# A change to a kernel

A Trainium2 kernel in Tile. Each change is traced through the code before it is run; then its result is given, and at the end why.

## The inputs

From the reference program:

~~~python
kernel_name = 'mk_adj_seq_d4_adj_256_b119c5'
~~~

The reference program's inputs, by name, type and shape:

~~~text
x: float32 [3327, 256]
adj: int32 [3327, 3327]
L0_gnn_Wt: float32 [64, 256]
L0_gnn_bt: float32 [64]
L0_gnn_Wa: float32 [1, 64]
L0_gnn_ba: float32 [1]
L0_gnn_Wp: float32 [256, 64]
L0_gnn_bp: float32 [256]
L0_gnn_gamma: float32 [256]
L0_gnn_beta: float32 [256]
L1_gnn_w_qkv: float32 [256, 768]
L1_gnn_w_proj: float32 [256, 256]
L1_gnn_b_proj: float32 [256]
L1_gnn_w1: float32 [256, 1024]
L1_gnn_b1: float32 [1024]
L1_gnn_w2: float32 [1024, 256]
L1_gnn_b2: float32 [256]
L1_gnn_g1: float32 [256]
L1_gnn_be1: float32 [256]
L1_gnn_g2: float32 [256]
L1_gnn_be2: float32 [256]
L2_gnn_w_qkv: float32 [256, 768]
L2_gnn_w_proj: float32 [256, 256]
L2_gnn_b_proj: float32 [256]
L2_gnn_w1: float32 [256, 1024]
L2_gnn_b1: float32 [1024]
L2_gnn_w2: float32 [1024, 256]
L2_gnn_b2: float32 [256]
L2_gnn_g1: float32 [256]
L2_gnn_be1: float32 [256]
L2_gnn_g2: float32 [256]
L2_gnn_be2: float32 [256]
L3_gnn_w_qkv: float32 [256, 768]
L3_gnn_w_proj: float32 [256, 256]
L3_gnn_b_proj: float32 [256]
L3_gnn_w1: float32 [256, 1024]
L3_gnn_b1: float32 [1024]
L3_gnn_w2: float32 [1024, 256]
L3_gnn_b2: float32 [256]
L3_gnn_g1: float32 [256]
L3_gnn_be1: float32 [256]
L3_gnn_g2: float32 [256]
L3_gnn_be2: float32 [256]
~~~

## The kernel

This version passes the check below. Parts that the changes do not touch are left out, as marked.

~~~python
from contextlib import ExitStack
import concourse.bass as bass
import concourse.tile as tile
from concourse import mybir
from concourse.masks import make_identity
from concourse._compat import with_exitstack
FP = mybir.dt.float32
BF = mybir.dt.bfloat16
I32 = mybir.dt.int32
AF = mybir.ActivationFunctionType
ALU = mybir.AluOpType
AX = mybir.AxisListType
PSUM = bass.MemoryType.PSUM
DRAM = bass.MemoryType.DRAM
P = 128
N = 3327
D = 256
HEADS = 8
HD = D // HEADS
FF = 1024
# ... lines 21 to 26 left out
NB = (N + P - 1) // P
# ... lines 28 to 31 left out
TB = 4
U32 = mybir.dt.uint32
CAPS = [40, 24, 22, 21, 20, 20, 19, 19, 18, 18, 17, 17, 17,
        16, 16, 15, 15, 15, 14, 14, 13, 13, 12, 12, 11, 10]
LMAX = CAPS[0]
# ... lines 37 to 42 left out
NBUF = 10
CB = 4
FAR = 2.0 ** 100
@with_exitstack
def general_path(ctx: ExitStack, tc: tile.TileContext, ins, out: bass.AP):
    nc = tc.nc
    const = ctx.enter_context(tc.tile_pool(name="const", bufs=1))
    dram = ctx.enter_context(tc.tile_pool(name="dram", bufs=1, space=DRAM))
    ps_big = ctx.enter_context(tc.tile_pool(name="ps_big", bufs=2, space=PSUM))
    ps_tr = ctx.enter_context(tc.tile_pool(name="ps_tr", bufs=2, space=PSUM))
    ps_acc = ctx.enter_context(tc.tile_pool(name="ps_acc", bufs=2, space=PSUM))
    small = ctx.enter_context(tc.tile_pool(name="small", bufs=4))
# ... lines 55 to 77 left out
    with tc.tile_pool(name="l0", bufs=1) as l0, tc.tile_pool(name="l0w", bufs=2) as l0w:
# ... lines 79 to 82 left out
        row = l0.tile([1, 3 * D + 2 * H0 + 1], FP, name="row")
        at = {}
# ... lines 85 to 94 left out
        pt = ps_tr.tile([P, TB, P], FP, tag="tr", name="pt_w")
# ... lines 96 to 100 left out
        def over_partitions(name, n):
            t = l0.tile([P, n], FP, name=f"b_{name}")
            ps = ps_acc.tile([P, D], FP, tag="acc", name=f"pb_{name}")
# ... lines 104 to 112 left out
        for blocks in GROUPS:
            g = blocks[0]
            gr = sum(ROWS[i] for i in blocks)
            pb = ps_big.tile([P, 2, 512], FP, tag="big", name=f"px_{g}")
# ... lines 117 to 123 left out
            for j, i in enumerate(blocks):
                r = ROWS[i]
                ps = ps_acc.tile([P, D], FP, tag="acc", name=f"ph_{i}")
# ... lines 127 to 138 left out
        big = [P, NB, H0]
# ... lines 140 to 147 left out
        for i in range(NB):
# ... lines 149 to 157 left out
            for k0 in range(0, NB, 8):
                ks = list(range(k0, min(k0 + 8, NB)))
                pt = ps_tr.tile([P, 8, P], BF, tag="tr", name=f"ptb_{i}_{k0}")
# ... lines 161 to 204 left out
        for i in range(NB):
            r = ROWS[i]
            pt = ps_tr.tile([P, TB, P], FP, tag="tr", name=f"ptn_{i}")
# ... lines 208 to 210 left out
            ps = ps_acc.tile([P, D], FP, tag="acc", name=f"pp_{i}")
# ... lines 212 to 218 left out
    keep = ctx.enter_context(tc.tile_pool(name="keep", bufs=1))
# ... lines 220 to 223 left out
    work = ctx.enter_context(tc.tile_pool(name="work", bufs=2))
# ... lines 225 to 227 left out
    def load_weights(L):
        w = {}
        def get(name):
            return ins[f"L{L}_gnn_{name}"]
# ... lines 232 to 241 left out
        pt = ps_tr.tile([P, TB, P], FP, tag="tr", name=f"ptc_{L}")
# ... lines 243 to 252 left out
    def qkv(L, w, blocks):
# ... lines 254 to 257 left out
        pb = ps_big.tile([P, 2, 512], FP, tag="big", name=f"pn_{L}_{g}")
# ... lines 259 to 267 left out
        for which, dst in ((0, qT), (1, kT)):
            pq = ps_big.tile([P, 2, 512], FP, tag="big", name=f"pq_{L}_{g}_{which}")
# ... lines 270 to 285 left out
    class Block:
        def __init__(self, L, w, i):
# ... lines 288 to 293 left out
            self.den = small.tile([P, HEADS], FP, tag="den", name=f"den_{self.id}")
        def scores(self, h):
            r, i = self.r, self.i
            p0, c = (h % 4) * HD, h // 4
            S = self.S[h] = scp.tile([P, N], FP, tag="S", name=f"S_{self.id}_{h}")
            part = small.tile([P, len(SCH)], FP, tag="part", name=f"part_{self.id}_{h}")
            for n, (c0, cw) in enumerate(SCH):
                pb = ps_big.tile([P, 2, 512], FP, tag="big", name=f"ps_{self.id}_{h}_{n}")
                pb = pb.rearrange("p a b -> p (a b)")
# ... lines 303 to 315 left out
        def values(self, h):
# ... lines 317 to 319 left out
            S = self.S.pop(h)
            def products(ks, sT):
                for j, k in enumerate(ks):
                    nc.tensor.matmul(self.acc[:r, h * HD:(h + 1) * HD], sT[:ROWS[k], j, :r],
                                     v_sb[:ROWS[k], k, h * HD:(h + 1) * HD],
                                     start=(k == 0), stop=(k == NB - 1))
            before = None
            for n, ks in enumerate(GROUPS):
                pt = ps_tr.tile([P, TB, P], FP, tag="tr", name=f"pt_{self.id}_{h}_{n}")
                for j, k in enumerate(ks):
                    nc.tensor.transpose(pt[:ROWS[k], j, :r], S[:r, k * P:k * P + ROWS[k]],
# ... lines 331 to 333 left out
                for j0, j1, kr in ((0, full, P), (full, len(ks), ROWS[-1])):
                    if j1 > j0:
                        copy = nc.scalar.copy if n % 2 == 0 else nc.vector.tensor_copy
                        copy(sT[:kr, j0:j1, :r], pt[:kr, j0:j1, :r])
# ... lines 338 to 343 left out
        def rest(self):
            return [self.project, self.norm, self.up, self.down]
        def project(self):
            r, w = self.r, self.w
            some = small.tile([P, HEADS], FP, tag="some", name=f"some_{self.id}")
            rec = small.tile([P, HEADS], FP, tag="rec", name=f"rec_{self.id}")
            nc.vector.tensor_scalar(some[:r], self.nmax[:r], -NONE_LEFT, None, ALU.is_lt)
            nc.vector.tensor_mul(rec[:r], self.den[:r], some[:r])
            nc.vector.reciprocal(rec[:r], rec[:r])
            nc.vector.tensor_mul(rec[:r], rec[:r], some[:r])
            o = work.tile([P, HEADS, HD], FP, tag="o", name=f"o_{self.id}")
            nc.vector.tensor_mul(o[:r], self.acc[:r].rearrange("p (h d) -> p h d", d=HD),
                                 rec[:r, :, None].to_broadcast([r, HEADS, HD]))
            o = o.rearrange("p h d -> p (h d)")
            pt = ps_tr.tile([P, TB, P], FP, tag="tr", name=f"pto_{self.id}")
            for c in range(2):
                nc.tensor.transpose(pt[:, c, :r], o[:r, c * P:(c + 1) * P], ident[:r, :r])
            oT = work.tile([P, 2, P], FP, tag="oT", name=f"oT_{self.id}")
            nc.vector.tensor_copy(oT[:, :, :r], pt[:, 0:2, :r])
            ps = ps_acc.tile([P, D], FP, tag="acc", name=f"ppr_{self.id}")
            for c in range(2):
                nc.tensor.matmul(ps[:r], oT[:, c, :r], w["w_proj"][:, c, :],
                                 start=(c == 0), stop=False)
            nc.tensor.matmul(ps[:r], ones[0:1, :r], w["b_proj"], start=False, stop=True)
            xi = x_sb[:r, self.i, :]
            nc.vector.tensor_add(xi, xi, ps[:r])
        def norm(self):
# ... lines 371 to 373 left out
            xn = work.tile([P, D], FP, tag="xn", name=f"xf_{self.id}")
            nc.vector.tensor_scalar(xn, xi, mv[:, 0, 0:1], rs[:, 0:1], ALU.subtract, ALU.mult)
            pt = ps_tr.tile([P, TB, P], FP, tag="tr", name=f"ptf_{self.id}")
            for c in range(2):
                nc.tensor.transpose(pt[:, c, :r], xn[:r, c * P:(c + 1) * P], ident[:r, :r])
            self.fT = work.tile([P, 2, P], FP, tag="fT", name=f"fT_{self.id}")
            norm_T(self.fT, pt, self.w["g2"], self.w["be2"], r)
        def up(self):
            r, w = self.r, self.w
            pb = ps_big.tile([P, 2, 512], FP, tag="big", name=f"pu_{self.id}")
            pb = pb.rearrange("p a (b c) -> p (a b) c", c=P)
            for f in range(FF // P):
                for c in range(2):
                    nc.tensor.matmul(pb[:, f, :r], w["w1"][:, c, f * P:(f + 1) * P],
                                     self.fT[:, c, :r], start=(c == 0), stop=(c == 1))
            self.gT = work.tile([P, FF // P, P], FP, tag="gT", name=f"gT_{self.id}")
            for f in range(FF // P):
                nc.scalar.activation(self.gT[:, f, :r], pb[:, f, :r], AF.Gelu_apprx_tanh,
                                     bias=w["b1"][:, f:f + 1])
        def down(self):
            r, w, i = self.r, self.w, self.i
            ps = ps_acc.tile([P, D], FP, tag="acc", name=f"pd_{self.id}")
            for f in range(FF // P):
                nc.tensor.matmul(ps[:r], self.gT[:, f, :r], w["w2"][:, f, :],
                                 start=(f == 0), stop=False)
            nc.tensor.matmul(ps[:r], ones[0:1, :r], w["b2"], start=False, stop=True)
            xi = x_sb[:r, i, :]
            nc.vector.tensor_add(xi, xi, ps[:r])
            if self.L == LAYERS[-1]:
                nc.sync.dma_start(out[i * P:i * P + r, :], xi)
    for L in LAYERS:
        w = load_weights(L)
        for blocks in GROUPS:
            qkv(L, w, blocks)
        late = []
        before = None
        for i in range(NB):
            b = Block(L, w, i)
            for h in range(HEADS):
                scores = b.scores(h)
                if before is not None:
                    pb, ph = before
                    next(scores)
                    next(scores)
                    for _ in pb.values(ph):
                        next(scores, None)
                    if late:
                        late.pop(0)()
                    if ph == HEADS - 1:
                        late = pb.rest()
# ... lines 424 to 427 left out
        for _ in b.values(h):
# ... lines 429 to 432 left out
def kernel_body(ctx: ExitStack, tc: tile.TileContext, ins, out: bass.AP):
    nc = tc.nc
    keep = ctx.enter_context(tc.tile_pool(name="s_keep", bufs=1))
    dram = ctx.enter_context(tc.tile_pool(name="s_dram", bufs=1, space=DRAM))
# ... lines 437 to 444 left out
def sparse_path(ctx, tc, ins, out, dram, flag):
    nc = tc.nc
    const = ctx.enter_context(tc.tile_pool(name="s_const", bufs=1))
    small = ctx.enter_context(tc.tile_pool(name="s_small", bufs=4))
    ident = const.tile([P, P], FP, name="s_ident")
    make_identity(nc, ident)
    ident_bf = const.tile([P, P], BF, name="s_ident_bf")
# ... lines 452 to 454 left out
    ones_bf = const.tile([P, P], BF, name="s_ones_bf")
    nc.vector.memset(ones_bf, 1.0)
# ... lines 457 to 479 left out
    class Norm:
# ... lines 481 to 493 left out
        def turn(self, j, v, work, pb):
            xn = work.tile([P, D], FP, tag="xn", name=f"xn_{self.name}_{j}")
            nc.scalar.activation(xn, v, AF.Identity, bias=self.nm[:, j:j + 1],
                                 scale=self.rs[:, j:j + 1])
            for c in range(2):
                nc.tensor.transpose(pb[c][:, j * P:(j + 1) * P], xn[:, c * P:(c + 1) * P], ident)
        def out(self, dst, pb, gain, shift):
            n = self.n * P
            for c in range(2):
                nc.scalar.activation(dst[:, c, :n], pb[c][:, :n], AF.Identity,
                                     bias=shift[:, c:c + 1], scale=gain[:, c:c + 1])
    def get(L, name):
        return ins[f"L{L}_gnn_{name}"]
    def gains(L, names, pool, ps, tag):
        cols = pool.tile([16, P], FP, tag="cols", name=f"cols{tag}_{L}")
        o, at = 0, {}
        for name in names:
            n = get(L, name).shape[0] // P
            nc.sync.dma_start(cols[o:o + n, :], get(L, name).rearrange("(c p) -> c p", p=P))
            at[name] = (o, n)
            o += n
        pt = ps(f"ptc{tag}_{L}")
        nc.tensor.transpose(pt[:, :o], cols[:o, :], ident[:o, :o])
        pv = pool.tile([P, 16], FP, tag="pv" + tag, name=f"pv{tag}_{L}")
        nc.scalar.copy(pv[:, :o], pt[:, :o])
        return {k: pv[:, a:a + n] for k, (a, n) in at.items()}
    def load_qkv(L, pool, ps):
        w = pool.tile([P, 2, 3 * D], FP, tag="w_qkv", name=f"s_w_qkv_{L}")
        nc.sync.dma_start(w, get(L, "w_qkv").rearrange("(c p) n -> p c n", p=P))
        return {"w_qkv": w, **gains(L, ("g1", "be1"), pool, ps, "a")}
    with tc.tile_pool(name="a", bufs=1) as a, tc.tile_pool(name="aw", bufs=2) as aw, \
            tc.tile_pool(name="a_tp", bufs=2, space=PSUM) as a_tp, \
            tc.tile_pool(name="a_ps", bufs=3, space=PSUM) as a_ps, \
            tc.tile_pool(name="a_acc", bufs=1, space=PSUM) as a_acc:
        def bank(name):
            return a_ps.tile([P, 512], FP, tag="bank", name=name)
        seg_i = a.tile([P, SEG], I32, name="seg_i")
        nc.gpsimd.iota(seg_i, pattern=[[1, SEG]], base=1, channel_multiplier=0)
        seg1 = a.tile([P, SEG], BF, name="seg1")
# ... lines 533 to 541 left out
        tri = a.tile([P, P], BF, name="tri")
# ... lines 543 to 562 left out
        row = a.tile([1, nrow], FP, name="s_row")
        o = 0
        for name, n in (("gamma", D), ("beta", D), ("bp", D), ("bt", H0), ("Wa", H0), ("ba", 1)):
            src = ins[f"L0_gnn_{name}"]
            nc.sync.dma_start(row[:, o:o + n], src if len(src.shape) == 2 else src[None, :])
# ... lines 568 to 572 left out
        nd = LMAX + 1
        deg = a.tile([P, NB], FP, name="deg")
        nc.vector.memset(deg, 0.0)
        lists = a.tile([P, NB, LMAX], FP, name="lists")
        OH = a.tile([P, NB, nd], BF, name="OH")
        rest_tri = a.tile([P, P], BF, name="rest_tri")
        nc.vector.tensor_sub(rest_tri, ones_bf, tri)
        places = a_acc.tile([P, 512], FP, tag="places", name="places")
        class Block:
            def __init__(self, i):
                self.i, self.r = i, ROWS[i]
            def load(self):
# ... lines 585 to 588 left out
                self.abf = aw.tile([P, PADDED], BF, tag="abf", bufs=3, name=f"s_abf_{i}")
# ... lines 590 to 593 left out
            def turn(self, aT):
                i = self.i
                for k0 in range(0, NB, 7):
                    ks = list(range(k0, min(k0 + 7, NB)))
                    pt = a_tp.tile([P, 8, P], BF, tag="tp", name=f"s_ptb_{i}_{k0}")
                    for m, k in enumerate(ks):
                        nc.tensor.transpose(pt[:, m, :], self.abf[:, k * P:(k + 1) * P], ident_bf)
                    nc.scalar.copy(aT[:, k0:k0 + len(ks), :], pt[:, :len(ks), :])
            def candidates(self):
                i = self.i
                v = aw.tile([P, NSEG, SEG], BF, tag="v", name=f"s_v_{i}")
                nc.vector.tensor_mul(v, self.abf.rearrange("p (s c) -> p s c", c=SEG),
                                     seg1[:, None, :].to_broadcast([P, NSEG, SEG]))
# ... lines 607 to 609 left out
            def list(self):
# ... lines 611 to 615 left out
                for k in range(0, LMAX, 8):
                    top = lists[:, i, k:k + 8]
                    nc.vector.max(out=top, in_=c2)
                    if k + 8 < LMAX:
                        nc.vector.match_replace(out=c2, in_to_replace=top, in_values=c2,
                                                imm_value=0.0)
        def setup():
            wtT = a.tile([P, 2, H0], FP, name="s_wtT")
            S.wpT = a.tile([H0, D], FP, name="s_wpT")
            pt, pt2 = bank("s_pt_w"), bank("s_pt_w2")
            for c in range(2):
                nc.tensor.transpose(pt[:, c * H0:(c + 1) * H0], wt_raw[:, c * P:(c + 1) * P],
                                    ident[:H0, :H0])
                nc.tensor.transpose(pt2[:H0, c * P:(c + 1) * P], wp_raw[:, c, :], ident)
            nc.vector.tensor_copy(wtT, pt[:, :2 * H0].rearrange("p (c h) -> p c h", c=2))
            nc.vector.tensor_copy(S.wpT, pt2[:H0, :D])
            brow = a.tile([P, nrow], FP, name="s_brow")
            for c0 in range(0, nrow, 512):
                cw = min(512, nrow - c0)
                pb = bank(f"s_pb_row_{c0}")
                nc.tensor.matmul(pb[:, :cw], ones[0:1, :], row[:, c0:c0 + cw],
                                 start=True, stop=True)
                nc.scalar.copy(brow[:, c0:c0 + cw], pb[:, :cw])
# ... lines 639 to 645 left out
            def x_turn(g):
                blocks = GROUPS[g]
                xT = aw.tile([P, 2, 512], FP, tag="hT", name=f"s_xT_{g}")
                for c in range(2):
                    pb = bank(f"s_px_{g}_{c}")
                    for j, i in enumerate(blocks):
                        nc.tensor.transpose(pb[:, j * P:(j + 1) * P],
                                            x_sb[:, i, c * P:(c + 1) * P], ident)
                    (nc.vector.tensor_copy if c else nc.scalar.copy)(
                        xT[:, c, :len(blocks) * P], pb[:, :len(blocks) * P])
                turned[g] = xT
            def h_of(g):
                blocks, xT = GROUPS[g], turned.pop(g)
                ph = bank(f"s_ph_{g}").rearrange("p (b h) -> p b h", h=H0)
                for j, i in enumerate(blocks):
# ... lines 661 to 663 left out
                full = [j for j, i in enumerate(blocks) if ROWS[i] == P]
                for j0, j1, r in ((0, len(full), P), (len(full), len(blocks), ROWS[-1])):
                    if j1 > j0:
                        i0 = blocks[j0]
                        nc.vector.tensor_add(
                            h_sb[:r, i0:i0 + j1 - j0, :], ph[:r, j0:j1, :],
                            bt_b[:r, None, :].to_broadcast([r, j1 - j0, H0]))
# ... lines 671 to 675 left out
            hs = S.hs = a.tile([P, NB, 3 * H0 + 1], BF, name="s_hs")
# ... lines 677 to 686 left out
            ph = bank("s_phsum")
# ... lines 688 to 692 left out
            nc.scalar.copy(S.hsum, ph[:, :H0])
            nc.vector.tensor_mul(rest, h_sb, wa_b[:, None, :].to_broadcast([P, NB, H0]))
# ... lines 695 to 698 left out
        class Group:
            def __init__(self, g):
# ... lines 701 to 703 left out
                self.pc = a_acc.tile([P, 512], FP, tag="den", name=f"s_pc_{g}")
# ... lines 705 to 712 left out
            def steps(self):
                return [self.copy, self.back, self.soft, self.mix, self.project, self.add,
                        self.norm, self.norm1, self.turn1, lambda: self.qkv(0),
                        lambda: self.qkv(2), self.store]
            def copy(self):
                g, w = self.g, self.n * P
                self.sa = aw.tile([P, 512], FP, tag="sa", bufs=1, name=f"s_sa_{g}")
                self.sc = aw.tile([H0 + 1, 512], FP, tag="sc", bufs=1, name=f"s_sc_{g}")
                nc.scalar.copy(self.sa[:, :w], self.pa[:, :w])
                nc.scalar.copy(self.sc[:, :w], self.pc[:H0 + 1, :w])
            def back(self):
                g, n, b0 = self.g, self.n, self.blocks[0]
                pb = bank(f"s_pback_{g}").rearrange("p (b d) -> p b d", d=P)
                for j in range(n):
                    nc.tensor.matmul(pb[:, j, :H0 + 1], self.sc[:, j * P:(j + 1) * P],
                                     ident[:H0 + 1, :H0 + 1], start=True, stop=False)
                    nc.tensor.matmul(pb[:, j, :H0], self.sa[:, j * P:(j + 1) * P], S.fold,
                                     start=False, stop=True)
                self.acc = aw.tile([P, 4, H0 + 1], FP, tag="acc", bufs=1, name=f"s_acc_{g}")
                nc.scalar.copy(self.acc[:, :n, :], pb[:, :n, :H0 + 1])
            def soft(self):
                g, n, b0 = self.g, self.n, self.blocks[0]
# ... lines 735 to 737 left out
                sg = S.s[:, b0:b0 + n]
                dg = deg[:, b0:b0 + n]
                nc.vector.tensor_copy(dg, self.acc[:, :n, H0])
                top = sv("top")
                nc.vector.tensor_scalar(top, dg, float(LMAX), None, ALU.min)
                nc.vector.tensor_tensor(OH[:, b0:b0 + n, :],
                                        num[:, None, :nd].to_broadcast([P, n, nd]),
                                        top[:, :, None].to_broadcast([P, n, nd]), ALU.is_equal)
                for j in range(n):
                    i = b0 + j
# ... lines 748 to 771 left out
            def mix(self):
                g, n, b0, acc = self.g, self.n, self.blocks[0], self.acc
                m1, m0, tt = self.m1, self.m0, self.tt
                z = aw.tile([P, 4], FP, tag="s_z", bufs=1, name=f"s_z_{g}")[:, :n]
                nc.vector.tensor_mul(z, deg[:, b0:b0 + n], m1)
# ... lines 777 to 784 left out
                nc.vector.tensor_sub(t3, S.hsum[:, None, :].to_broadcast(shape), acc[:, :n, :H0])
                nc.vector.tensor_mul(t3, t3, m0[:, :, None].to_broadcast(shape))
                nc.vector.tensor_mul(nb, acc[:, :n, :H0], m1[:, :, None].to_broadcast(shape))
                nc.vector.tensor_add(nb, nb, t3)
            def project(self):
                g, n = self.g, self.n
                pt = bank(f"s_ptn_{g}")
                for j in range(n):
                    nc.tensor.transpose(pt[:H0, j * P:(j + 1) * P], self.nb[:, j, :], ident)
                nT = aw.tile([H0, 512], FP, tag="nT", bufs=1, name=f"s_nT_{g}")
                nc.scalar.copy(nT[:, :n * P], pt[:H0, :n * P])
                self.ps = []
                for j0 in range(0, n, 2):
                    ps = bank(f"s_pp_{g}_{j0}").rearrange("p (b d) -> p b d", d=D)
                    for j in range(2):
                        nc.tensor.matmul(ps[:, j, :], ones[0:1, :], row[:, 2 * D:3 * D],
                                         start=True, stop=False)
                        nc.tensor.matmul(ps[:, j, :], nT[:, (j0 + j) * P:(j0 + j + 1) * P], S.wpT,
                                         start=False, stop=True)
                    self.ps.append(ps)
            def add(self):
                b0 = self.blocks[0]
                self.n0 = Norm(self.n, f"l0_{self.g}")
                for k, ps in enumerate(self.ps):
                    xg = x_sb[:, b0 + 2 * k:b0 + 2 * k + 2, :]
                    nc.vector.tensor_add(xg, xg, ps)
                for j, i in enumerate(self.blocks):
                    self.n0.stats(j, x_sb[:, i, :])
                self.n0.scale()
            def norm(self):
                self.n1 = Norm(self.n, f"q1_{self.g}")
                for j, i in enumerate(self.blocks):
# ... lines 817 to 821 left out
            def norm1(self):
                for j, i in enumerate(self.blocks):
                    self.n1.stats(j, x_sb[:, i, :])
                self.n1.scale()
            def turn1(self):
                g = self.g
                self.hT = aw.tile([P, 2, 512], FP, tag="hT", name=f"s_hT_{g}")
                pb = [bank(f"s_pn_{g}_{c}") for c in range(2)]
                for j, i in enumerate(self.blocks):
                    self.n1.turn(j, x_sb[:, i, :], aw, pb)
                self.n1.out(self.hT, pb, S.w1["g1"], S.w1["be1"])
            def qkv(self, j0):
                if j0 == 0:
                    self.ql = aw.tile([P, 4, D + LMAX], FP, tag="ql", name=f"ql_{self.g}")
                for j in range(j0, min(j0 + 2, self.n)):
                    i = self.blocks[j]
                    pk, pq = bank(f"s_pk_{i}"), bank(f"s_pq_{i}")
                    for ps, c0, c1 in ((pk, D, 3 * D), (pq, 0, D)):
                        for c in range(2):
                            nc.tensor.matmul(ps[:, :c1 - c0], self.hT[:, c, j * P:(j + 1) * P],
                                             S.w1["w_qkv"][:, c, c0:c1],
                                             start=(c == 0), stop=(c == 1))
                    kvr = aw.tile([P, 2 * D], FP, tag="kvr", name=f"s_kvr_{i}")
                    nc.scalar.copy(kvr, pk)
                    nc.scalar.mul(self.ql[:, j, :D], pq[:, :D], -HD ** -0.5)
                    nc.scalar.dma_start(kv[1][1 + i * P:1 + (i + 1) * P, :2 * D], kvr)
            def store(self):
                n, b0 = self.n, self.blocks[0]
                nc.vector.tensor_copy(self.ql[:, :n, D:].bitcast(I32), lists[:, b0:b0 + n, :])
                rows = t1[b0 * P:(b0 + n) * P, :].rearrange("(b p) c -> p b c", p=P)
                nc.scalar.dma_start(rows[:, :, :D], x_sb[:, b0:b0 + n, :])
# ... lines 853 to 859 left out
        def some(n):
            for _ in range(n):
                if late:
                    late.pop(0)()
        def turn(i):
            if i % 2 == 0:
                pairs[i // 2] = aw.tile([P, NB, 2 * P], BF, tag="aT", name=f"s_aT_{i}")
            c0 = i % 2 * P
            blk[i].turn(pairs[i // 2][:, :, c0:c0 + P])
        def sums(i):
            groups[i // 4].sums(i % 4 // 2, pairs.pop(i // 2))
            if i % 4 == 3 or i == NB - 1:
                late.extend(groups[i // 4].steps())
        blk[0].load()
        for i in range(NB):
# ... lines 875 to 877 left out
            if i == 0:
                S.w1 = load_qkv(1, a, bank)
# ... lines 880 to 890 left out
        before = a.tile([P, nd], FP, name="before")
# ... lines 892 to 903 left out
        nc.vector.tensor_mul(t, OH, more[:, None, :].to_broadcast([P, NB, nd]))
# ... lines 905 to 909 left out
        nc.vector.tensor_copy(wide, rank[:, :, None].to_broadcast(list(wide.shape)))
        nc.scalar.dma_start(kv[1][1:, 2 * D:].rearrange("(b p) c -> p b c", p=P), wide)
        some(1)
        hib = aw.tile([P, NB, NB], BF, tag="abf", bufs=3, name="hib")
        lim = a.tile([P, NB], FP, name="lim")
        nc.vector.tensor_scalar(lim, num[:, :NB], 1.0, float(P), ALU.add, ALU.mult)
        rank_b = rank[:, :, None].to_broadcast([P, NB, NB])
        nc.vector.tensor_tensor(hib, rank_b, lim[:, None, :].to_broadcast([P, NB, NB]), ALU.is_ge)
        hi = a.tile([P, NB], FP, name="hi")
        nc.vector.tensor_reduce(hi, hib, AX.X, ALU.add)
        lo = a.tile([P, NB], BF, name="lo")
        nc.vector.scalar_tensor_tensor(lo, hi, -float(P), rank, ALU.mult, ALU.add)
        num_bf = a.tile([P, P], BF, name="num_bf")
        nc.vector.tensor_copy(num_bf, num)
        some(1)
        oh_lo = aw.tile([P, NB, P], BF, tag="v", name="oh_lo")
        nc.vector.tensor_tensor(oh_lo, num_bf[:, None, :].to_broadcast([P, NB, P]),
                                lo[:, :, None].to_broadcast([P, NB, P]), ALU.is_equal)
        ids = aw.tile([P, NB, 2, NB], BF, tag="abf", bufs=3, name="ids")
        nc.vector.tensor_tensor(hib, num[:, None, :NB].to_broadcast([P, NB, NB]),
                                hi[:, :, None].to_broadcast([P, NB, NB]), ALU.is_equal)
        nc.vector.tensor_mul(ids[:, :, 0, :], hib, num[:, :NB, None].to_broadcast([P, NB, NB]))
        nc.vector.tensor_scalar(ids[:, :, 1, :], hib, part, None, ALU.mult)
        pp = bank("pp_perm")
# ... lines 934 to 943 left out
        full = aw.tile([P, NB, LMAX], FP, tag="v", name="full")
        nc.vector.tensor_scalar(full, lists, 0.0, None, ALU.is_gt)
        cnt = a.tile([P, NB], FP, name="cnt")
        nc.vector.tensor_reduce(cnt, full, AX.X, ALU.add)
        bad = a.tile([P, NB], FP, name="bad")
        nc.vector.tensor_tensor(bad, deg, cnt, ALU.not_equal)
        worst = const.tile([P, 1 + nd], FP, name="worst")
        nc.vector.memset(worst, 0.0)
        nc.vector.tensor_reduce(worst[:, 0:1], bad, AX.X, ALU.add)
        first = [min([b for b in range(NB) if CAPS[b] <= d], default=NB) for d in range(nd)]
        top = a.tile([1, nd], FP, name="top")
        d = 0
        while d < nd:
            e = d
            while e < nd and first[e] == first[d]:
                e += 1
            nc.vector.memset(top[:, d:e], float(P * first[d]))
            d = e
        nc.vector.tensor_tensor(worst[0:1, 1:], more[0:1, :], top, ALU.is_gt)
        nc.vector.tensor_scalar(worst[0:1, 1:2], before[0:1, 0:1], 1.0, None, ALU.is_gt)
    big = ctx.enter_context(tc.tile_pool(name="b1", bufs=1))
    wts = ctx.enter_context(tc.tile_pool(name="b_wts", bufs=1))
    ring = ctx.enter_context(tc.tile_pool(name="b_ring", bufs=NBUF))
    work = ctx.enter_context(tc.tile_pool(name="b_work", bufs=2))
# ... lines 968 to 997 stand in the diff
    def gather_rows(b):
        nc.gpsimd.indirect_dma_start(
# ... lines 1000 to 1016 stand in the diff
        def issue(self):
            if self.issued == len(self.groups):
                return
            L, W = self.L, KVW[self.L]
            b, s0 = self.groups[self.issued]
            self.issued += 1
            while L == 1 and self.rows < min(NB, ORDER.index(b) + 3):
                gather_rows(ORDER[self.rows])
                self.rows += 1
            n = min(GS, CAPS[b] - s0)
            t = ring.tile([P, GS * KVW[1]], FP, tag="kv", name=f"kv_{L}_{b}_{s0}")
            t = t[:, :GS * W].rearrange("p (s c) -> p s c", c=W)
            for s in range(n):
                k = 2 * D + s0 + s
                nc.gpsimd.indirect_dma_start(
# ... lines 1032 to 1049 stand in the diff
                nc.scalar.copy(t2[:, b, 2 * D + s0:2 * D + s0 + n].bitcast(I32), t[:, :n, 2 * D])
        def softmax(self, b):
            L, S = self.L, CAPS[b]
            sc = self.sc[b][:, :S, :]
            mx = small.tile([P, 1], FP, tag="mx", name=f"mx_{L}_{b}")
            nc.vector.tensor_tensor_reduce(
                sc, sc, pad[b][:, :, None].to_broadcast([P, S, HEADS]), 1.0, FAR,
                ALU.add, ALU.min, mx)
            nc.scalar.activation(sc, sc, AF.Exp, bias=mx, scale=-1.0)
        def weights(self, b):
            L, S = self.L, CAPS[b]
            sc = self.sc[b][:, :S, :]
# ... lines 1062 to 1068 stand in the diff
            n = min(GS, S - s0)
            t = self.tiles.pop((b, s0))
            if s0 == 0:
                while len(self.po) > 1:
                    self.short.pop(0)()
                self.po[b] = ps_o.tile([P, 512], FP, tag="o", name=f"po_{L}_{b}")
            v = t[:, :n, D:2 * D].rearrange("p s (h d) -> p s h d", d=HD)
# ... lines 1076 to 1082 stand in the diff
                                 start=(s0 + s == 0), stop=(s0 + s + 2 >= S),
                                 skip_group_check=True)
            self.issue()
            if s0 + GS >= S:
                self.short += self.block(b)
        def block(self, b):
            L, w, c = self.L, self.w, {}
            x = t2[:, b, :D]
            chunk = CHUNK[b]
            if b == chunk[0]:
                self.n2 = Norm(len(chunk), f"f{L}_{b}")
# ... lines 1094 to 1102 stand in the diff
                        nc.tensor.matmul(pt[:, k * P:(k + 1) * P], c["o"][:, k0:k0 + P], ident,
# ... lines 1104 to 1124 stand in the diff
            n = len(blocks) * P
            b0 = blocks[0]
            x = [t2[:, b, :D] for b in blocks]
            js = range(len(blocks))
            c = {}
            def both(*fs):
                return lambda: [f() for f in fs]
# ... lines 1132 to 1138 stand in the diff
                return one.tile([P, 2, CB * P], FP, tag="hT", name=f"{tag}T_{L}_{b0}")
            def to_hT(key, tag, gain, shift):
                c["hT"] = cols(tag)
                c[key].out(c["hT"], c[tag], gain, shift)
            def up(f):
                c["pu", f] = bank(f"pu_{L}_{b0}_{f}")
                for e in range(2):
                    nc.tensor.matmul(c["pu", f][:, :n], w["w1"][:, e, f * P:(f + 1) * P],
                                     c["hT"][:, e, :n], start=(e == 0), stop=(e == 1))
            def gelu(f):
                g = c["gT", f] = work.tile([P, CB * P], FP, tag="gT", bufs=4,
                                           name=f"gT_{L}_{b0}_{f}")
                nc.scalar.activation(g[:, :n], c.pop(("pu", f))[:, :n], AF.Gelu_apprx_tanh,
# ... lines 1152 to 1170 stand in the diff
                        nc.tensor.transpose(pb[:, k:k + P], c["yT"][:, e, j * P:(j + 1) * P], ident)
            def add(j):
                k = j % 2 * D
                nc.vector.tensor_add(x[j], x[j], c["pd", j // 2 * 2][:, k:k + D])
                if nxt is not None:
                    if j == 0:
                        c["n1"] = Norm(len(blocks), f"n{L}_{b0}")
# ... lines 1178 to 1184 stand in the diff
                                         nxt["w_qkv"][:, e, c0:c1], start=(e == 0), stop=(e == 1))
            def keep(j):
                b = blocks[j]
                kvr = work.tile([P, 2 * D], FP, tag="kvr", name=f"kvr_{L}_{b}")
                nc.scalar.copy(kvr, c["pk", j])
                nc.scalar.mul(t2[:, b, D:2 * D], c["pq", j][:, :D], -HD ** -0.5)
                nc.scalar.dma_start(kv[L + 1][b * P:(b + 1) * P, :], kvr)
            def store(j):
                b = blocks[j]
                r = ROWS[b]
                nc.gpsimd.indirect_dma_start(
                    out=out, in_=t2[:r, b, :D], in_offset=None,
                    out_offset=bass.IndirectOffsetOnAxis(ap=perm[:r, b:b + 1].bitcast(U32), axis=0))
            def at(cost, *fs):
                return (cost, lambda: [f() for f in fs])
            c["n2"] = n2
            k = n / 512
# ... lines 1202 to 1217 stand in the diff
            if nxt is not None:
                steps += [at(2, lambda: c["n1"].scale()), *(at(2, t) for t in turns("n1", "n")),
                          at(2, lambda: to_hT("n1", "n", nxt["g1"], nxt["be1"])),
                          at(3, lambda: qkv(0))]
                for j in js:
                    fs = [lambda j=j: keep(j)]
                    if j + 1 < len(blocks):
                        fs.append(lambda j=j: qkv(j + 1))
                    steps.append(at(3, *fs))
            else:
# ... lines 1228 to 1261 stand in the diff
                value()
                self.some()
            self.rate = 4.0
            while self.short or self.long:
                self.some()
    w = load_rest(1)
    for L in LAYERS:
        nxt = load_qkv(L + 1, wts, bank) if L < LAYERS[-1] else None
        Layer(L, w, nxt).run()
        if nxt is not None:
            w = load_rest(L + 1)
    total = const.tile([P, 1], FP, name="total")
    nc.vector.tensor_scalar(least, least, 1e30, None, ALU.is_gt)
    nc.vector.tensor_reduce(total, least, AX.X, ALU.add)
    nc.vector.tensor_add(worst[:, 0:1], worst[:, 0:1], total)
    pw = bank("pw_flag")
    nw = worst.shape[1]
    nc.tensor.matmul(pw[:, :nw], ones, worst, start=True, stop=True)
    nc.vector.tensor_reduce(total[0:1, :], pw[0:1, :nw], AX.X, ALU.add)
    nc.vector.tensor_scalar(total[0:1, :], total[0:1, :], 0.0, None, ALU.is_gt)
    nc.vector.tensor_copy(flag, total[0:1, :])
_L0 = ["Wt", "bt", "Wa", "ba", "Wp", "bp", "gamma", "beta"]
_LN = ["w_qkv", "w_proj", "b_proj", "w1", "b1", "w2", "b2", "g1", "be1", "g2", "be2"]
_INS = ["x", "adj"] + [f"L0_gnn_{n}" for n in _L0] + [f"L{i}_gnn_{n}" for i in (1, 2, 3) for n in _LN]
# ... lines 1286 to 1302 left out
~~~

## The check

Each version is built for the chip and then run in the instruction-level simulator with its race detector on. The run must end, and the outputs must be finite and agree with the reference within bounds. A version can fail by a data race, a semaphore race, a deadlock, NaN or inf, wrong values, a read of memory that it has not written, or a refusal by the build. The simulator fills memory that was never written with NaN and refuses most reads of bytes that still belong to an earlier tile. Tile gives a tile its slot at its first write; tiles of one tag take their slots in the order in which the code first writes them, while other ready work may be reordered; a deadlock over slots is found when the kernel is built. The race detector takes semaphore waits and drains, with what follows from them, as order. Queue order serves between TensorE's matmuls and transposes, except in the row-tile case below; on another engine it does not order a compute instruction's write after an earlier compute instruction's read, whatever the distance. It also counts as data races, when nothing orders them, two engines on one PSUM bank and 32-partition quadrant, reads included; two matmuls from different row tiles of one tiling mode into one bank and quadrant; and two Pool instructions in which different Q7 cores both read or both write the same 16 partitions, the cores being counted from each operand's start partition. A wait on an engine's compute instruction covers its earlier compute instructions. Most reads of SBUF or PSUM bytes last written under another tensor's name are refused, padding included.

## Change 1, to the kernel above

~~~diff
--- before.py
+++ after.py
@@ -968,30 +968,37 @@
     one = ctx.enter_context(tc.tile_pool(name="b_one", bufs=1))
     ps_o = ctx.enter_context(tc.tile_pool(name="b_ps_o", bufs=2, space=PSUM))
     ps_y = ctx.enter_context(tc.tile_pool(name="b_ps_y", bufs=2, space=PSUM))
-    ps_r = ctx.enter_context(tc.tile_pool(name="b_ps_r", bufs=1, space=PSUM))
-    ps_b = ctx.enter_context(tc.tile_pool(name="b_ps_b", bufs=3, space=PSUM))
+    ps_b = ctx.enter_context(tc.tile_pool(name="b_ps_b", bufs=2, space=PSUM))
+    ps_q = ctx.enter_context(tc.tile_pool(name="b_ps_q", bufs=1, space=PSUM))
+    q2 = ps_q.tile([P, 2, D], FP, name="q2")
+    w2 = ps_q.tile([P, 2, D], FP, name="w2")
     t2 = big.tile([P, NB, T1W], FP, name="t2")
     pads = big.tile([P, sum(CAPS)], BF, name="pads")
     pad = [pads[:, sum(CAPS[:b]):sum(CAPS[:b + 1])] for b in range(NB)]
     least = big.tile([P, HEADS], FP, name="least")
     nc.vector.memset(least, 0.0)
-    bp3 = big.tile([96, D], BF, name="bp3")
-    nc.vector.memset(bp3, 0.0)
+    bias3 = big.tile([96, 2, D], BF, name="bias3")
+    nc.vector.memset(bias3, 0.0)
     def bank(name):
         return ps_b.tile([P, 512], FP, tag="b", name=name)
+    def ybank(name):
+        return ps_y.tile([P, 512], FP, tag="y", name=name)
     def load_rest(L):
         w = gains(L, ("g2", "be2", "b1", "b2"), wts, bank, "b")
         for name, c, n in (("w_proj", 2, D), ("w1", 2, FF), ("w2", 8, D)):
             w[name] = wts.tile([P, c, n], FP, tag=name, name=f"s_{name}_{L}")
             nc.sync.dma_start(w[name], get(L, name).rearrange("(c p) n -> p c n", p=P))
         room = work.tile([P, 2 * D], FP, tag="kvr", name=f"s_row_{L}")
-        row, part3 = room[:96, :D], room[:96, D:D + D // 2].bitcast(BF)
+        part3 = work.tile([P, 2 * D], FP, tag="kvr", name=f"s_part_{L}")[:96, :D].bitcast(BF)
+        row = room[:96, :]
         nc.vector.memset(row, 0.0)
         for p in (0, 32, 64):
-            nc.sync.dma_start(row[p:p + 1, :], get(L, "b_proj")[None, :])
+            for k, name in enumerate(("b_proj", "b2")):
+                nc.sync.dma_start(row[p:p + 1, k * D:(k + 1) * D], get(L, name)[None, :])
         for p in (0, 32, 64):
             nc.vector.tensor_copy(part3, row)
-            nc.vector.tensor_copy(bp3[p:p + 1, :], part3[p:p + 1, :])
+            nc.vector.tensor_copy(bias3[p:p + 1, :, :].rearrange("p a b -> p (a b)"),
+                                  part3[p:p + 1, :])
             if p < 64:
                 nc.vector.tensor_sub(row, row, part3)
         return w
@@ -1000,17 +1007,19 @@
             out=t2[:, b, :], out_offset=None, in_=t1,
             in_offset=bass.IndirectOffsetOnAxis(ap=perm[:, b:b + 1].bitcast(U32), axis=0))
     ORDER = [b for k in range(NB // 2) for b in (NB - 1 - k, k + 1)][:NB - 1] + [0]
-    CHUNK = {}
-    for k, b in enumerate(ORDER):
-        first = k // CB * CB
-        CHUNK[b] = ORDER[first:first + CB]
+    CHUNK, at = {}, 0
+    for n in [CB - 1] + [CB] * ((NB - CB - 2) // CB) + [2, 1]:
+        for b in ORDER[at:at + n]:
+            CHUNK[b] = ORDER[at:at + n]
+        at += n
+    assert at == NB
     slots = {b: [(b, s) for s in range(0, CAPS[b], GS)] for b in ORDER}
     class Layer:
         def __init__(self, L, w, nxt):
             self.L, self.w, self.nxt = L, w, nxt
             self.groups = [g for b in ORDER for g in slots[b]]
             self.issued = 0
-            self.tiles, self.sc, self.po = {}, {}, {}
+            self.tiles, self.sc, self.wp, self.q, self.po = {}, {}, {}, {}, {}
             self.rows = 0
             self.short, self.long = [], []
             self.rate = self.credit = 0.0
@@ -1032,18 +1041,21 @@
                     out=t[:, s, :], out_offset=None, in_=kv[L],
                     in_offset=bass.IndirectOffsetOnAxis(ap=t2[:, b, k:k + 1].bitcast(U32), axis=0))
             self.tiles[b, s0] = t
+        def take_q(self, b):
+            self.q[b] = q2[:, ORDER.index(b) % 2, :]
+            nc.scalar.copy(self.q[b], t2[:, b, D:2 * D])
         def scores(self, b, s0):
             L, S = self.L, CAPS[b]
             n = min(GS, S - s0)
             t = self.tiles[b, s0]
             if s0 == 0:
-                self.sc[b] = work.tile([P, LMAX, HEADS], FP, tag="sc", bufs=3, name=f"sc_{L}_{b}")
+                self.sc[b] = work.tile([P, LMAX, HEADS], FP, tag="sc", name=f"sc_{L}_{b}")
                 if L == 1:
                     nc.vector.tensor_scalar(pad[b],
                                             t2[:, b, 2 * D:2 * D + S].bitcast(I32),
                                             0.0, FAR, ALU.is_equal, ALU.mult)
             k = t[:, :n, :D]
-            nc.vector.tensor_mul(k, k, t2[:, b, None, D:2 * D].to_broadcast([P, n, D]))
+            nc.vector.tensor_mul(k, k, self.q[b][:, None, :].to_broadcast([P, n, D]))
             nc.vector.tensor_reduce(self.sc[b][:, s0:s0 + n, :],
                                     k.rearrange("p s (h d) -> p s h d", d=HD), AX.X, ALU.add)
             if L == 1:
@@ -1062,7 +1074,11 @@
             den = small.tile([P, HEADS], FP, tag="den", name=f"den_{L}_{b}")
             nc.vector.tensor_reduce(den, sc.rearrange("p s h -> p h s"), AX.X, ALU.add)
             nc.vector.reciprocal(den, den)
-            nc.vector.tensor_mul(sc, sc, den[:, None, :].to_broadcast([P, S, HEADS]))
+            wp = self.wp[b] = sc
+            if S * HEADS <= D:
+                wp = w2[:, ORDER.index(b) % 2, :S * HEADS]
+                wp = self.wp[b] = wp.rearrange("p (s h) -> p s h", h=HEADS)
+            nc.vector.tensor_mul(wp, sc, den[:, None, :].to_broadcast([P, S, HEADS]))
             nc.vector.tensor_max(least, least, den)
         def values(self, b, s0):
             L, S = self.L, CAPS[b]
@@ -1076,7 +1092,7 @@
             vw = work.tile([P, GS * D], FP, tag="vw", bufs=3, name=f"vw_{L}_{b}_{s0}")
             nc.vector.tensor_mul(
                 vw[:, :n * D].rearrange("p (s h d) -> p s h d", h=HEADS, d=HD), v,
-                self.sc[b][:, s0:s0 + n, :, None].to_broadcast([P, n, HEADS, HD]))
+                self.wp[b][:, s0:s0 + n, :, None].to_broadcast([P, n, HEADS, HD]))
             for s in range(0, n, 2):
                 m = min(2, n - s) * D
                 nc.tensor.matmul(self.po[b][:, :m], ident, vw[:, s * D:s * D + m],
@@ -1094,9 +1110,9 @@
             n2 = self.n2
             def copy():
                 c["o"] = work.tile([P, 2 * D], FP, tag="o", name=f"o_{L}_{b}")
-                nc.scalar.copy(c["o"], self.po.pop(b))
+                nc.scalar.copy(c["o"], self.po[b])
             def turn():
-                pt = c["pt"] = bank(f"pto_{L}_{b}")
+                pt = self.po[b]
                 for k in range(2):
                     for h in range(2):
                         k0 = h * D + k * P
@@ -1104,21 +1120,22 @@
                                          start=(h == 0), stop=(h == 1))
             def copy_T():
                 c["oT"] = work.tile([P, 2 * P], FP, tag="oT", name=f"oT_{L}_{b}")
-                nc.scalar.copy(c["oT"], c["pt"][:, :2 * P])
+                nc.scalar.copy(c["oT"], self.po[b][:, :2 * P])
             def project():
-                ps = c["ps"] = ps_r.tile([P, 512], FP, tag="r", name=f"ppr_{L}_{b}")
-                nc.tensor.matmul(ps[:, :D], ones_bf[:96, :], bp3, start=True, stop=False)
+                ps = self.po[b][:, D:]
+                nc.tensor.matmul(ps, ones_bf[:96, :], bias3[:, 0, :], start=True, stop=False)
                 for k in range(2):
-                    nc.tensor.matmul(ps[:, :D], c["oT"][:, k * P:(k + 1) * P], w["w_proj"][:, k, :],
+                    nc.tensor.matmul(ps, c["oT"][:, k * P:(k + 1) * P], w["w_proj"][:, k, :],
                                      start=False, stop=(k == 1))
             def add():
-                nc.vector.tensor_add(x, x, c["ps"][:, :D])
+                nc.vector.tensor_add(x, x, self.po.pop(b)[:, D:])
                 n2.stats(chunk.index(b), x)
                 if b == chunk[-1]:
                     self.long += self.chunk(chunk, n2)
                     at = ORDER.index(b) + 1
                     turns = sum(len(slots[i]) for i in ORDER[at:at + CB])
-                    self.rate = sum(cost for cost, _ in self.long) / max(turns - 2, 1)
+                    turns = 5 if at == NB - 1 else turns - 2
+                    self.rate = sum(cost for cost, _ in self.long) / max(turns, 1)
             return [copy, turn, copy_T, project, lambda: None, add]
         def chunk(self, blocks, n2):
             L, w, nxt = self.L, self.w, self.nxt
@@ -1132,7 +1149,7 @@
             def turns(key, tag):
                 def turn(j):
                     if j == 0:
-                        c[tag] = [bank(f"p{tag}_{L}_{b0}_{k}") for k in range(2)]
+                        c[tag] = [ybank(f"p{tag}_{L}_{b0}_{k}") for k in range(2)]
                     c[key].turn(j, x[j], work, c[tag])
                 return [both(*(lambda j=j: turn(j) for j in js[k:k + 2])) for k in js[::2]]
             def cols(tag):
@@ -1152,19 +1169,27 @@
                                      bias=w["b1"][:, f:f + 1])
             def down(f):
                 if f == 0:
-                    c["py"] = [ps_y.tile([P, 512], FP, tag="y", name=f"py_{L}_{b0}_{k}")
-                               for k in range(2)]
+                    c["py"] = [ybank(f"py_{L}_{b0}_{k}") for k in range(min(len(blocks), 2))]
                 g = c.pop(("gT", f))
+                last = f == FF // P - 1
+                if len(blocks) == 1:
+                    py = c["pd", 0] = c["py"][0]
+                    nc.tensor.matmul(py[:, :D], g[:, :P], w["w2"][:, f, :], start=(f == 0),
+                                     stop=False)
+                    if last:
+                        nc.tensor.matmul(py[:, :D], ones_bf[:96, :], bias3[:, 1, :], start=False,
+                                         stop=True)
+                    return
                 for e in range(2):
                     nc.tensor.matmul(c["py"][e][:, :n], w["w2"][:, f, e * P:(e + 1) * P],
-                                     g[:, :n], start=(f == 0), stop=(f == FF // P - 1))
+                                     g[:, :n], start=(f == 0), stop=last)
             def shift():
                 c["yT"] = cols("y")
                 for e in range(2):
                     nc.scalar.activation(c["yT"][:, e, :n], c["py"][e][:, :n], AF.Identity,
                                          bias=w["b2"][:, e:e + 1])
             def back(j0):
-                pb = c["pd", j0] = bank(f"pd_{L}_{b0}_{j0}")
+                pb = c["pd", j0] = ybank(f"pd_{L}_{b0}_{j0}")
                 for j in js[j0:j0 + 2]:
                     for e in range(2):
                         k = (j - j0) * D + e * P
@@ -1178,7 +1203,8 @@
                     c["n1"].stats(j, x[j])
             def qkv(j):
                 b = blocks[j]
-                pk, pq = c["pk", j], c["pq", j] = bank(f"pk_{L}_{b}"), bank(f"pq_{L}_{b}")
+                room = bank if j % 2 else ybank
+                pk, pq = c["pk", j], c["pq", j] = room(f"pk_{L}_{b}"), room(f"pq_{L}_{b}")
                 for ps, c0, c1 in ((pk, D, 3 * D), (pq, 0, D)):
                     for e in range(2):
                         nc.tensor.matmul(ps[:, :c1 - c0], c["hT"][:, e, j * P:(j + 1) * P],
@@ -1202,16 +1228,16 @@
             steps = [at(2, n2.scale), *(at(2, t) for t in turns("n2", "f")),
                      at(2, lambda: to_hT("n2", "f", w["g2"], w["be2"]))]
             F = FF // P
-            for f in range(F + 3):
-                fs = []
-                if 0 <= f - 2 < F:
-                    fs.append(lambda f=f: gelu(f - 2))
-                if 0 <= f - 3 < F:
-                    steps.append(at(2 * k, *fs, lambda f=f: down(f - 3)))
-                    fs = []
-                if f < F or fs:
-                    steps.append(at(2 * k, *fs, *([lambda f=f: up(f)] if f < F else [])))
-            steps += [at(1.5, shift), at(1.5, lambda: back(0))]
+            for f in range(F + 2):
+                fs = [lambda f=f: up(f)] if f < F else []
+                if 0 <= f - 1 < F:
+                    fs.append(lambda f=f: gelu(f - 1))
+                if fs:
+                    steps.append(at(2 * k, *fs))
+                if f > 1:
+                    steps.append(at(2 * k, lambda f=f: down(f - 2)))
+            if len(blocks) > 1:
+                steps += [at(1.5, shift), at(1.5, lambda: back(0))]
             if len(blocks) > 2:
                 steps.append(at(1.5, lambda: back(2)))
             steps += [at(1, lambda j=j: add(j)) for j in js]
@@ -1228,34 +1254,37 @@
                 steps += [at(1, lambda j=j: store(j)) for j in js]
             return steps
         def some(self):
-            for _ in range(2 if len(self.short) > 6 else 1):
-                if self.short:
-                    self.short.pop(0)()
+            if self.short:
+                self.short.pop(0)()
             self.credit = min(self.credit + self.rate, 8.0)
             while self.long and self.credit > 0:
                 cost, step = self.long.pop(0)
                 self.credit -= cost
                 step()
+            if self.short:
+                self.short.pop(0)()
         def run(self):
             for _ in range(NBUF):
                 self.issue()
+            self.take_q(ORDER[0])
             todo, wait = [], {}
             def value():
                 if todo[0][1] == 0:
                     self.weights(todo[0][0])
                 self.values(*todo.pop(0))
             for k, b in enumerate(ORDER):
-                while k > 2 and todo and todo[0][0] == ORDER[k - 3]:
-                    value()
                 for g in slots[b]:
                     self.scores(*g)
+                    if g == slots[b][-1]:
+                        self.softmax(b)
+                        if k + 1 < NB:
+                            self.take_q(ORDER[k + 1])
                     for i in wait:
                         wait[i] += 1
-                    for _ in range(2 if len(todo) > NBUF // 2 else 1):
+                    for _ in range(2 if len(todo) > NBUF // 2 or b == 0 else 1):
                         if todo and wait[todo[0][0]] > 1:
                             value()
                     self.some()
-                self.softmax(b)
                 todo += slots[b]
                 wait[b] = 0
             while todo:
~~~

### Trace

1. Hunks, in order.
 - Pools: `ps_r` goes, `ps_b` drops 3→2, and `ps_q` (bufs=1) holds `q2` and `w2`. `bias3 [96,2,D]` replaces `bp3`, and `ybank` draws on tag "y".
 - `load_rest`: `row` becomes 512 wide, and `part3` is a second "kvr" tile.
 - `CHUNK` sizes change.
 - `take_q` copies q into PSUM. "sc" goes to the pool's 2 slots. `scores` reads `self.q`.
 - `weights` writes a `w2` half, and `values` reads `self.wp`.
 - `block` reuses the `po` bank for transpose and projection; `add` pops it.
 - `chunk`: "y" banks for turns, back and even qkv; a one-block `down`; new step order.
 - `some` and `run`: the forced `value()` loop goes, and `softmax` moves inside the group loop.

2. PSUM space. `[P,2,D]` fp32 is 2·256·4 = 2048 B, one bank. `q2` and `w2` differ in variable and name, so they take two banks. The sum is ps_o 2 + ps_y 2 + ps_b 2 + ps_q 2 = 8, the same as 2+2+1+3 before. The phase-one pools end with their `with`. It fits. In SBUF, "sc" loses 40·8·4 = 1280 B per partition and `bias3` adds 512 B, so use falls.

3. `load_rest`. `room[:96,:]` is memset over all 512 columns, then the bias rows arrive at partitions 0, 32 and 64. `part3` is `[:96,:D].bitcast(BF)`: 256 fp32 give 512 bf16, matching `row`. `tensor_copy(part3, row)` writes all of it before the row copy and the subtraction read it. `room` and `part3` are live together, and "kvr" in `work` has 2 slots. Partitions and quadrants match in each copy. The rows of `bias3` outside 0, 32 and 64 are zero from the memset. The three-part split is unchanged.

4. `CHUNK`: 3 + 4·((26−4−2)//4 = 5) + 2 + 1 = 26, so the assert holds. ORDER is 25,1,24,2,…,13,0. The inner `at` names in `add` and `chunk` are locals of their own.

5. Is q written before `take_q` reads it? In layer 1 the first `issue` gathers rows until `self.rows` is 3. When scores of ORDER[k] run, its group has been issued, so at least min(NB, k+3) rows are gathered, covering k+1. In later layers `keep` wrote `t2[:, b, D:2*D]` in the previous `run`, which drains `self.long`. Half (k+1)%2 last served k−1, whose scores were all emitted earlier. So the values are right.

6. Is the `q2` bank a conflict? ScalarE writes one half while VectorE may read the other, in the same bank and quadrants. The Trainium skill calls that a collision for any two different engines. Both halves are views of one tile, and Tile serializes a same-bank pair of engines within a tensor. Program order never asks for the reverse, so no cycle forms. The operands are legal: an fp32 write, and `tensor_mul(k, k, q)` has one PSUM input.

7. `w2`: 256 columns hold S·8 for S ≤ 32. Only block 0 (S=40, 320) exceeds that and stays in `sc`. VectorE alone touches the bank. `values` takes `v` from SBUF and `wp` from PSUM, again one PSUM input. `weights(k)` runs only when `todo[0][1] == 0`, after all values of k−1, hence after those of k−2 that read this half. Tile tracks that write after read.

8. Can `self.tiles[b, s0]` be missing now that the forced loop is gone? `GS` is in left-out lines; 4 is tried (block 0 gives ten groups against NBUF=10). A group is present while scored minus valued is below 10 before it.
 - Block 25: 3 scored.
 - Block 1 (6 groups): values start at g2; at the end 9 scored, 3 valued, lead 6.
 - Block 24 (3): g1 lead 7, g2 lead 8 then two values, g3 lead 7 then 6, with three of block 1 left.
 - Block 2: 7 then 5, and so on, ending at 6. The pattern repeats.
 - The 5- and 4-group blocks in the middle end near 5 or 6.
 - Block 0: `b == 0` clears six old ones in g1 to g3. Before g10 the lead is 9, so the last group was issued.
 No missing key results for that size.

9. "sc" with two slots: block ORDER[k] needs the tile of k−2 released, whose last reader is `weights(k−2)`. In the trips above `weights` of block 1 precedes block 2's first scores, and that of 24 precedes 23's. Block 0's tile is read through its values, drained before the next layer. No slot cycle shows.

10. `po` reuse. Accumulation ends, `copy` reads all 512 columns, `turn` writes [0:256), `copy_T` reads them, `project` writes [256:512), and `add` reads those. Does `start=True` destroy anything? By the Trainium skill it clears bits over the bank, not data. Column half k=1 starts after k=0 has both its products. `project` comes after `copy_T`, and its three matmuls are contiguous. No open sum is lost. With odd S the last accumulating matmul covers only 256 columns, but those carry `skip_group_check`, and `copy` already read all 512 before the change. Every pair of engines here is on one tile, where Tile serializes a same-bank pair.

11. `po` slots: before a new one, `while len(self.po) > 1` runs short steps until `add` pops the oldest. Values finish per block before the next starts, so the steps of both held blocks are in `short`; it cannot run empty. At most two are held, for two slots.

12. "y" order in a chunk: two turn banks, freed by `to_hT`; two `py`, freed by `shift`; `pd` 0 and 2, freed by the adds; two for n1; then pk and pq of even j, freed by `keep(j)` before qkv(j+2). `long` is one list, so chunks do not interleave. "b": `up(f)` comes before `gelu(f−1)`, holding two banks; odd qkv holds two, with `keep(1)` before qkv(3).

13. Steps: f=0 gives up 0; f=1 up 1, gelu 0; f=2 up 2, gelu 1, down 0; f=8 gelu 7, down 6; f=9 down 7. All 8 run. In the one-block case `g[:, :P]` is FF by rows and `w2[:, f, :]` FF by D, so `py[:, :D]` is rows by D. `bias3[:, 1, :]` closes it, and `add(0)` reads `c["pd",0][:, 0:D]`. A three-block chunk makes `back(2)` with one block, and `add(2)` reads pd 2 at 0.

14. `softmax(b)` now follows the last group's scores directly, still after every score write and before `weights`. Only timing moves. `Norm` is largely left out; its tile slots are not judged.

15. No fault was found. The riskiest access is the shared `q2` bank, written by ScalarE beside VectorE reads. It is closed by `self.q[b] = q2[:, ORDER.index(b) % 2, :]` being a view of one tracked tile. Second is `po` reuse, closed by the order `[copy, turn, copy_T, project, …, add]`. The version is expected to pass.

Verdict before the run: it passes the check (chance of passing: 84 in 100).

### Result

The version passed the check. It also gave the right result on a Trainium2 chip.

## Why change 1 passed

A near version read memory that it had not written, or went out of bounds:

~~~text
RuntimeError: Attempt to read data for sbuf tensor t2_4630 (id: 547) accessed memory that's potentially conflicting with
  - s_brow_303 (line 632, id: 43)
  - s_hs_466 (line 676, id: 52)
~~~

From that version to this one:

~~~diff
--- before.py
+++ after.py
@@ -1265,7 +1265,7 @@
                 self.short.pop(0)()
         def run(self):
-            self.take_q(ORDER[0])
             for _ in range(NBUF):
                 self.issue()
+            self.take_q(ORDER[0])
             todo, wait = [], {}
             def value():
~~~

The easiest break is the first read of q from `t2` in layer 1. `take_q` moves the read of q ahead of the scores: `nc.scalar.copy(self.q[b], t2[:, b, D:2 * D])`. In layer 1 only `gather_rows`, called inside `issue`, writes those columns before this read; `keep` writes them later, for the next layer. The first call loops `while L == 1 and self.rows < min(NB, ORDER.index(b) + 3)` with `ORDER.index(b)` 0, so it gathers three rows, `ORDER[0]` among them. `run` keeps this right by placing `self.take_q(ORDER[0])` after `for _ in range(NBUF): self.issue()`.

The near version differs only in that order. Its message names a read of `t2` over bytes that conflict with `s_brow` and `s_hs`, both tiles of the earlier pool `a`. The reader is the copy in `take_q`, the one access that the diff moves, issued before any gather. Tile orders a read after writes already in the program; a gather issued later cannot serve it. The deciding rule is the check's: most reads of bytes last written under another tensor's name are refused. On a chip the copy would take leftover bytes as q for that block (not run).

Later calls are safe: scoring block k means its group was issued, so min(26, k+3) rows are gathered, covering k+1.

The trace in hindsight. The forecast was right. Step 5 decided it: "the first `issue` gathers rows until `self.rows` is 3" recounts as min(26, 0+3) = 3, and the k+1 cover holds. It did not quote the order of `take_q` and the issue loop in `run`, the line the near version breaks; the final step ranked the `q2` bank riskiest instead. Step 8 rests on a guessed `GS` of 4; with that value its leads recount, six old groups before block 0 and lead 9 before its tenth group. Step 14 leaves part of `Norm` open. The result settles the open doubts over `self.tiles`, the "sc" slots and `Norm` for this version.

To carry over. When a change adds an early copy of a tile that gathers fill, find the first call of that copy and check that the gather of those rows is issued before it in program order, in the layer where nothing else has written the tile.
